# A change to a kernel

A Trainium2 kernel in raw Bass. Each change is traced through the code before it is run; then its result is given, and at the end why.

## The inputs

From the reference program:

~~~python
kernel_name = 'mk_hybrid_d1_jaxref_r8_fd46b3'
~~~

The reference program's inputs, by name, type and shape:

~~~text
L0_attn_a_X: float32 [1, 2048, 128]
L0_attn_a_Wq: float32 [4, 128, 128]
L0_attn_a_Wk: float32 [4, 128, 128]
L0_attn_a_Wv: float32 [4, 128, 128]
L0_attn_a_Wg: float32 [4, 128, 128]
L0_attn_a_Wo: float32 [4, 128, 128]
L0_attn_a_W1: float32 [4, 128, 256]
L0_attn_a_W2: float32 [4, 256, 128]
L0_attn_a_ln_scale: float32 [128]
L0_attn_a_ln_bias: float32 [128]
L0_attn_a_gn_scale: float32 [4, 128]
L0_attn_a_gn_bias: float32 [4, 128]
L0_attn_b_conv_w: float32 [128, 1, 4]
L0_attn_b_conv_b: float32 [128]
L0_attn_b_qk_w: float32 [256, 128]
L0_attn_b_v_w: float32 [256, 128]
L0_attn_b_g_w: float32 [256, 128]
L0_attn_b_g_b: float32 [256]
L0_attn_b_o_w: float32 [128, 256]
L0_attn_b_ln_g: float32 [128]
L0_attn_b_ln_b: float32 [128]
L0_attn_b_freqs: float32 [16, 16]
L0_attn_b_gamma: float32 [16, 1, 1]
L0_ffn_gate_w: float32 [8, 128]
L0_ffn_shared_gate: float32 [256, 128]
L0_ffn_shared_up: float32 [256, 128]
L0_ffn_shared_down: float32 [128, 256]
L0_ffn_r_gate: float32 [8, 256, 128]
L0_ffn_r_up: float32 [8, 256, 128]
L0_ffn_r_down: float32 [8, 128, 256]
~~~

## The kernel

This version passes the check below. Parts that the changes do not touch are left out, as marked.

~~~python
from contextlib import ExitStack
import numpy as np
import concourse.bass as bass
from concourse import mybir
ALU = mybir.AluOpType
ACT = mybir.ActivationFunctionType
AX = mybir.AxisListType
F32 = mybir.dt.float32
I32 = mybir.dt.int32
P = 128
T = 2048
NCH = T // P
D = 128
LAYERS, HEADS, DH, FA = 4, 8, 16, 256
QUARTER = HEADS // 2
GROUPS = NCH // 2
# ... lines 17 to 22 stand in the diff
STEP_SCALE = (3 / 8) ** 0.2
SEED_SCALE = -(STEP_SCALE / 2) ** (1 / 3)
SEED = float(0x5F3759DF) + float(np.log2(-SEED_SCALE)) * 2.0 ** 23 - 2.0 ** 31 + 30000.0
def routing_tables():
    earlier = (np.arange(P)[:, None] < np.arange(P)[None, :]).astype(np.float32)
    ones = np.ones((P, P), np.float32)
    rows = [EXPERTS - np.arange(EXPERTS), np.arange(TILES),
            (np.arange(EXPERTS * NCH) % NCH != 0)]
    return np.concatenate([earlier, ones] + [np.tile(r.astype(np.float32)[None], (P, 1)) for r in rows], 1)
def retention_tables():
    gam = (np.float32(1.0) - np.exp(np.linspace(np.log(1 / 32), np.log(1 / 64), HEADS))
           .astype(np.float32)).astype(np.float64)
    inv = (np.float32(1.0) / np.power(np.float32(10000.0), np.arange(0, DH, 2, dtype=np.float32)
                                      / np.float32(DH))).astype(np.float32)
    ang = (np.arange(T, dtype=np.float32)[:, None] * inv[None, :]).astype(np.float64)
    cos, sin = np.cos(ang), np.sin(ang)
    i = np.arange(T) % P
    up = gam[None, :] ** i[:, None]
    down = gam[None, :] ** (-i[:, None].astype(np.float64))
    ct = np.zeros((T, 2, HEADS, DH // 2, 2))
    st = np.zeros((T, 2, HEADS, DH // 2, 2))
# ... lines 44 to 47 left out
    rot = np.stack([ct.reshape(NCH, P, 256), st.reshape(NCH, P, 256)], 0)
    rot = np.ascontiguousarray(rot.transpose(2, 0, 1, 3)).astype(np.float32)
    head = np.arange(D) // DH
    hm = (head[:, None] % QUARTER == np.arange(QUARTER)[None, :]).astype(np.float32)
    block = (head[:, None] == head[None, :]).astype(np.float32)
    causal = (np.arange(P)[:, None] <= np.arange(P)[None, :]).astype(np.float32)
    dec = np.repeat((gam[head] ** P)[:, None], NCH, 1)
    dec[:, NCH - 1] = 0.0
    eye = np.eye(P, dtype=np.float32)
    small = np.concatenate([eye, causal, block, hm, dec, routing_tables()], 1).astype(np.float32)
    return rot, np.ascontiguousarray(small)
def wait(eng, sem, value):
    if isinstance(value, int) and value <= 0:
        return
    eng.wait_ge(sem, value)
def spread(ap, axis, n):
    shape = list(ap.shape)
    shape[axis] = n
    return ap.broadcast_to(shape)
def build(nc, a, outs):
    ctx = ExitStack()
    with ctx:
        def sb(name, shape, dt=F32):
            return ctx.enter_context(nc.sbuf_tensor(name, shape, dt))
        def sem(name):
            return ctx.enter_context(nc.semaphore(name))
        xin = sb("xin", [P, NCH, D])
        resid = sb("resid", [P, NCH, D])
        stats = sb("next_stats", [P, NCH, 6])
        small = sb("small", [P, 5 * P + QUARTER + NCH + EXPERTS + TILES + EXPERTS * NCH])
        eye, causal, block = small[:, 0:P], small[:, P:2 * P], small[:, 2 * P:3 * P]
        headmask = small[:, 3 * P:3 * P + QUARTER]
        decay = small[:, 3 * P + QUARTER:3 * P + QUARTER + NCH]
        banks = ctx.enter_context(nc.psum_tensor("banks", [P, 8, 512], F32))
        at = 3 * P + QUARTER + NCH
        route = {}
        for name, n in (("earlier", P), ("ones", P), ("rev", EXPERTS), ("tile_no", TILES),
                        ("restart", EXPERTS * NCH)):
            route[name] = small[:, at:at + n]
            at += n
        ffn_w = {
            "gate": sb("gate_sb", [P, EXPERTS]),
            "s_gu": sb("s_gu_sb", [P, 4, P]),
# ... lines 91 to 104 stand in the diff
              "o": sb("o_sb", [P, 2, D]), "g_b": sb("g_b_sb", [P, 2]), "conv_w": sb("conv_w_sb", [P, 4]),
              "conv_b": sb("conv_b_sb", [P, 1]), "ln_g": sb("ln_g_sb", [P, D]),
# ... lines 107 to 117 stand in the diff
    yield
    eng.wait_ge(chain, n)
    eng.tensor_tensor(tmp, y, y, ALU.mult).then_inc(chain, 1)
    yield
# ... lines 122 to 139 left out
    eng.scalar_tensor_tensor(out=out, in0=tmp, scalar=5 * STEP_SCALE ** 4, in1=y, op0=ALU.add,
                             op1=ALU.mult).then_inc(done, 1)
def rsqrt(*args):
    for _ in rsqrt_steps(*args):
# ... lines 144 to 150 stand in the diff
        def sb(name, shape, dt=F32):
            return ctx.enter_context(nc.sbuf_tensor(name, shape, dt))
        def sem(name):
            return ctx.enter_context(nc.semaphore(name))
# ... lines 155 to 162 left out
        stats = sb("stats", [P, 4, 6])
# ... lines 164 to 178 left out
        qk = sb("qk", [P, RING, 2, 2, D])
        qkT = sb("qkT", [P, RING, 2, 2, P])
        qexp = sb("qexp", [P, 2, 2, QUARTER, P])
        ve = sb("ve", [P, RING, 2, 4, 2, 2, DH])
        th = sb("th", [P, RING, 2, D])
        gate = sb("gate", [P, RING, 2, D])
        gs = sb("gs", [P, RING, 2, D])
        gb = sb("gb", [P, RING, 2, D])
# ... lines 187 to 189 left out
        yT = sb("yT", [P, 2, P])
        yc = sb("yc", [P, RING, 2, D])
        sq = sb("sq", [P, 2, D])
        gyT = sb("gyT", [P, 2, P])
# ... lines 194 to 205 stand in the diff
            "v_mean", "v_centred",
            "qkT_sb", "qexp_act", "att_raw", "yT_sb", "yc_sb", "sq_ready", "gyT_sb", "xzT_sb", "v_sb",
            "h_sb", "hT_sb",
            "rot_sum", "att_masked_rest", "gsb_ready",
# ... lines 210 to 215 left out
        def pair(t, g):
            p2 = (g & (GROUPS - 1)) * 2
            return t[:, bass.ds(p2, 2), :]
        def layer(g):
            return (g >> 3) & (LAYERS - 1)
        LAG = 7
        def run(step):
            def go(eng):
                for t in range(STEPS + LAG):
                    step(t, t % RING, lambda n: 0 <= t - n < STEPS)
            return go
        with nc.Block() as blk:
            @blk.sync
            def _(sp):
                x_by_chunk = a["X"].rearrange("b (c p) d -> p (b c) d", p=P)
                sp.dma_start(xin[:, 0:EARLY], x_by_chunk[:, 0:EARLY]).then_inc(s["loaded_early_x"], 16)
                sp.dma_start(small[:], a["small"]).then_inc(loaded_small, 16)
                for n, name in enumerate(("Wq", "Wk", "Wv", "Wg")):
                    sp.dma_start(wqkvg[:, 0, n, :], a[name][0]).then_inc(s["loaded_first"], 16)
                for at in range(EARLY, NCH, 4):
                    sp.dma_start(rot[:, :, at:at + 4], a["rot"][:, :, at:at + 4]).then_inc(s["loaded_w"], 16)
                for n, name in enumerate(("Wq", "Wk", "Wv", "Wg")):
                    sp.dma_start(wqkvg[:, 1:, n, :], a[name][1:].rearrange("l c d -> c l d")) \
                      .then_inc(s["loaded_w"], 16)
                sp.dma_start(wo[:], a["Wo"].rearrange("l c d -> c l d")).then_inc(s["loaded_w"], 16)
                sp.dma_start(w1[:], a["W1"].rearrange("l c f -> c l f")).then_inc(s["loaded_w"], 16)
                sp.dma_start(w2[:], a["W2"].rearrange("l (f c) d -> c l f d", c=P)).then_inc(s["loaded_w"], 16)
                sp.dma_start(ffn_w["gate"][:], a["gateT"]).then_inc(loaded_ffn, 16)
# ... lines 244 to 251 stand in the diff
                   .then_inc(s["loaded_first"], 16)
                act.dma_start(lnsb[:, 1:2], a["ln_bias"].rearrange("(c o) -> c o", o=1)) \
                   .then_inc(s["loaded_first"], 16)
                act.dma_start(xin[:, EARLY:], a["X"].rearrange("b (c p) d -> p (b c) d", p=P)[:, EARLY:]) \
                   .then_inc(loaded_x, 16)
                act.dma_start(rot[:, :, 0:EARLY], a["rot"][:, :, 0:EARLY]).then_inc(s["loaded_early_rot"], 16)
                for dst, name in ((gns, "gn_scale"), (gnb, "gn_bias")):
                    act.dma_start(dst[:], a[name].partition_broadcast(P)).then_inc(s["loaded_w"], 16)
                act.wait_ge(s["loaded_first"], 16 * N_FIRST)
                def raw_scores(g, c):
                    wait(act, s["y_ready"], 2 * g + c - 1)
                    wait(act, s["att_ready"], 2 * g + c + 1)
                    act.activation(att[:, c, HALF:HEADS], b_att[:, HALF:HEADS], ACT.Copy) \
                       .then_inc(s["att_raw"], 1)
                def step(t, u, on):
                    if on(4):
                        g, v = t - 4, (u - 4) % RING
                        wait(act, s["gyt_ready"], g - 3)
                        wait(act, s["ytok_ready"], g + 1)
                        act.activation(yc[:, v].rearrange("p a b -> p (a b)"), b_y[:, 0:256], ACT.Copy) \
                           .then_inc(s["yc_sb"], 1)
                    if on(2):
                        g, v = t - 2, (u - 2) % RING
                        wait(act, s["qkt_ready"], g + 1)
                        wait(act, s["y_ready"], 2 * g - 6)
                        act.activation(qkT[:, v].rearrange("p a b c -> p (a b c)"), b_t, ACT.Copy) \
                           .then_inc(s["qkT_sb"], 1)
                    if on(2):
                        g, v = t - 2, (u - 2) % RING
                        wait(act, s["qkT_sb"], g + 1)
                        wait(act, s["att_ready"], 2 * g - 2)
                        for hd in range(QUARTER):
                            ins = act.activation(qexp[:, v % 2, :, hd, :], qkT[:, v, 0], ACT.Copy,
                                                 scale=headmask[:, hd:hd + 1])
                        ins.then_inc(s["qexp_act"], 1)
                    if on(7):
# ... lines 288 to 290 left out
                        act.activation(hT[:].rearrange("p a b -> p (a b)"), b_t, ACT.Copy) \
# ... lines 292 to 304 left out
                    if on(3):
# ... lines 306 to 308 left out
                        act.activation(yT[:].rearrange("p a b -> p (a b)"), b_y[:, 0:256], ACT.Copy) \
                           .then_inc(s["yT_sb"], 1)
                    if on(5):
# ... lines 312 to 314 left out
                        act.activation(gyT[:].rearrange("p a b -> p (a b)"), b_xz[:, 0:256], ACT.Copy) \
                           .then_inc(s["gyT_sb"], 1)
                    if on(4):
                        g, v = t - 4, (u - 4) % RING
# ... lines 319 to 321 left out
                    if on(0):
# ... lines 323 to 326 left out
                        for c in range(2):
                            src = b_vg[:, 256 * c:256 * c + D].rearrange("p (q j d) -> p q j d", q=4, j=2)
                            dst = ve[:, v, c].rearrange("p q e j d -> p q (e j) d")[:, :, 0:4:3, :]
                            act.activation(dst, src, ACT.Copy)
# ... lines 331 to 339 left out
                           .then_inc(s["h_sb"], 1)
                run(step)(act)
            @blk.gpsimd
# ... lines 343 to 349 stand in the diff
                    pool.tensor_tensor(att[:, c, HALF:HEADS], att[:, c, HALF:HEADS],
# ... lines 351 to 356 stand in the diff
                        pool.wait_ge(s["loaded_w"], 16 * N_W)
                        pool.tensor_scalar(gns[:], gns[:], 0.5, None, ALU.mult).then_inc(s["halved"], 1)
                        pool.tensor_scalar(gnb[:], gnb[:], 0.5, None, ALU.mult).then_inc(s["halved"], 1)
                        pool.wait_ge(s["halved"], 2)
                    if on(2):
                        g, v = t - 2, (u - 2) % RING
                        wait(pool, s["gate_ready"], g + 1)
                        wait(pool, s["gy_ready"], g - 3)
                        for dst, tab in ((gs, gns), (gb, gnb)):
                            row = spread(tab[:, bass.ds(layer(g), 1), :], 1, 2)
                            ins = pool.tensor_tensor(dst[:, v], gate[:, v], row, ALU.mult)
                        ins.then_inc(s["gsb_ready"], 1)
                    if on(1):
                        g, v = t - 1, (u - 1) % RING
                        wait(pool, s["rot_ready"], g + 1)
                        wait(pool, s["kv_ready"], g - 3)
                        wait(pool, s["qkt_ready"], g - 3)
                        pool.tensor_tensor(qk[:, v].rearrange("p a b c -> p (a b c)"),
                                           cosq[:].rearrange("p a b -> p (a b)"),
                                           sinq[:].rearrange("p a b -> p (a b)"), ALU.add) \
                            .then_inc(s["rot_sum"], 1)
                    if on(2):
                        masked(t - 2, 0)
                run(step)(pool)
            @blk.tensor
            def _(pe):
                pe.wait_ge(s["loaded_first"], 16 * N_FIRST)
                pe.wait_ge(loaded_small, 16)
                pe.wait_ge(s["zeroed"], 2)
                def scores(g, v, c):
# ... lines 387 to 389 left out
                    for hh in range(2):
                        rows = slice(64 * hh, 64 * hh + 64)
                        ins = pe.matmul(b_att[:, 4 * hh:4 * hh + 4, :], qkT[rows, v, 1, c],
                                        qexp[rows, v % 2, c], start=True, stop=True)
# ... lines 394 to 410 left out
                def step(t, u, on):
                    w = (u - 3) % RING
                    if isinstance(t, int) and t == 5:
                        pe.wait_ge(s["loaded_w"], 16 * N_W)
# ... lines 415 to 424 left out
                    if on(7):
# ... lines 426 to 428 left out
                        for n in range(4):
                            ins = pe.transpose(b_t[:, n * P:n * P + P],
                                               h[:, n // 2, (n % 2) * P:(n % 2) * P + P], eye)
# ... lines 432 to 435 left out
                    if on(7):
# ... lines 437 to 443 left out
                        for c in range(2):
                            for f in range(2):
                                ins = pe.matmul(b_sum[:, c * P:c * P + P], hT[:, 2 * c + f],
                                                w2[:, bass.ds(layer(g), 1), f, :], start=(f == 0),
# ... lines 448 to 521 left out
            def _(dve):
# ... lines 523 to 539 left out
                def normalise_input(part, lo, hi):
                    dve.wait_ge(s["start_rs"], part + 1)
# ... lines 542 to 545 left out
                    dve.wait_ge(s["resid_init"], part + 1)
                def centre_values(part, lo, hi):
# ... lines 548 to 550 left out
                    dve.wait_ge(s["v_mean"], part + 1)
# ... lines 552 to 558 left out
                dve.wait_ge(s["loaded_early_x"], 16)
                input_statistics(0, 0, EARLY, 2)
                normalise_input(0, 0, EARLY)
                dve.wait_ge(s["zeroed"], 2)
                dve.wait_ge(s["loaded_first"], 16 * N_FIRST)
                centre_values(0, 0, 1)
                def masked(g, c):
                    wait(dve, s["y_ready"], 2 * g + c - 1)
                    wait(dve, s["att_ready"], 2 * g + c + 1)
                    dve.tensor_tensor(att[:, c, 0:HALF], b_att[:, 0:HALF],
                                      spread(causal.unsqueeze(1), 1, HALF), ALU.mult).then_inc(s["att_masked"], 1)
# ... lines 570 to 609 left out
                def step(t, u, on):
                    if isinstance(t, int) and t == 1:
                        dve.wait_ge(loaded_x, 16)
                        input_statistics(1, EARLY, NCH, 2 + 3 + RS_LINKS)
                        dve.wait_ge(loaded_small, 16)
                        dve.wait_ge(s["loaded_early_rot"], 16)
                    if isinstance(t, int) and t == EARLY // 2:
                        normalise_input(1, EARLY, NCH)
                        dve.wait_ge(s["loaded_w"], 16 * N_W)
# ... lines 619 to 640 left out
                    if on(6):
                        for c in range(2):
                            ins = dve.bn_stats(stats[:, 2 + c],
                                               resid[:, bass.ds(((t - 6) & 7) * 2 + c, 1), :])
# ... lines 645 to 652 left out
                    if hi > lo:
                        for n in range(lo, hi):
                            ins = dve.bn_aggr(mv[:, n], stats[:, n])
# ... lines 656 to 669 left out
                    if on(1):
                        next(newton)
                        gates(t - 1, (u - 1) % RING)
# ... lines 673 to 675 left out
                    if hi > lo:
                        wait(dve, s["xzt_ready"], t)
                        for n in range(lo, hi):
                            g = t if n < 2 else t - 6
                            ins = dve.tensor_scalar(xz[:, n], resid[:, bass.ds((g & 7) * 2 + n % 2, 1), :],
# ... lines 681 to 685 left out
                    if on(5):
                        g, yv = t - 5, yc[:, v5].rearrange("p c (a d) -> p (c a) d", d=DH)
                        dve.tensor_tensor(yv, yv, spread(rs[:, 4:20].unsqueeze(2), 2, DH), ALU.mult) \
# ... lines 689 to 705 left out
                    if isinstance(t, int) and t >= STEPS:
                        for g in ([GROUPS - LAG - 1] if t == STEPS else []) + [GROUPS - LAG + t - STEPS]:
                            dve.wait_ge(s["x_next"], STEPS - GROUPS + g + 1)
                            p2 = slice(2 * g, 2 * g + 2)
                            dve.tensor_tensor(xin[:, p2], xin[:, p2], resid[:, p2], ALU.add) \
                               .then_inc(s["joined"], 1)
                            dve.wait_ge(s["joined"], g + 1)
                            for c in range(2 * g, 2 * g + 2):
                                dve.bn_stats(out_stats[:, c], xin[:, c])
                run(step)(dve)
def ffn_semaphores(nc, ctx):
    names = ("ones_set", "aggr_done", "rs_chain", "rs_ready", "xn_ready", "xnT_psum",
             "xnT_ready", "logits_ready", "route_chain", "hot_ready", "ranks_ready", "slot_ready",
             "expert_ready", "top_ready", "score_tanh", "xs_ready", "gate_psum", "up_psum", "gate_silu", "hs_ready",
             "shared_ready", "shared_added", "scattered", "xt_psum", "xtT_ready",
             "gu_ready", "silr_ready", "hr_ready", "y_psum", "yt_ready",
# ... lines 722 to 736 stand in the diff
        def sb(name, shape, dt=F32):
            return ctx.enter_context(nc.sbuf_tensor(f"ffn{call}_{name}", shape, dt))
        mv = sb("mv", [P, NCH, 2])
        var, vy, vt, rs = (sb(n, [P, NCH]) for n in ("var", "vy", "vt", "rs"))
        xn = sb("xn", [P, NCH, D])
        xnT = sb("xnT", [P, NCH, P])
        top_logit = sb("top_logit", [P, NCH])
        tied = sb("tied", [P, NCH, EXPERTS])
        first = sb("first", [P, NCH])
        hot = sb("hot", [P, EXPERTS, NCH])
        upto = sb("upto", [P, EXPERTS, NCH])
        place = sb("place", [P, EXPERTS, NCH])
        ntiles, tiles_upto, tiles_before, all_one = (sb(n, [P, EXPERTS]) for n in
                                                     ("ntiles", "tiles_upto", "tiles_before", "all_one"))
        slot_f = sb("slot_f", [P, NCH])
        slot = sb("slot", [P, NCH], mybir.dt.uint32)
        past = sb("past", [P, TILES, EXPERTS])
# ... lines 754 to 772 stand in the diff
                    step(t, t % RING, t // RING, lambda lag: 0 <= t - lag < TILES)
            return go
        with nc.Block() as blk:
            @blk.sync
            def _(sp):
                if tables:
                    tables.load(sp)
# ... lines 780 to 790 stand in the diff
                        sp.wait_ge(s["added"], b + 1)
                        part = slice(BLK * b, BLK * b + BLK)
                        sp.dma_start(rows[:, part], x[:, part]).then_inc(s["out_stored"], 16)
                    sp.wait_ge(s["out_stored"], 16 * NCH // BLK)
            @blk.gpsimd
            def _(pool):
                pool.memset(all_one[:], 1.0).then_inc(s["ones_set"], 1)
# ... lines 798 to 824 stand in the diff
                    act.wait_ge(s["xnT_psum"], b + 1)
                    act.activation(xnT[:, 4 * b:4 * b + 4].rearrange("p a b -> p (a b)"), banks[:, b, :],
                                   ACT.Copy).then_inc(s["xnT_ready"], 1)
                act.wait_ge(s["top_ready"], 1)
                act.activation(score[:], top_logit[:], ACT.Tanh, scale=0.5).then_inc(s["score_tanh"], 1)
                for b in range(NCH // BLK):
                    act.wait_ge(s["gate_psum"], b + 1)
                    wait(act, s["hs_ready"], b)
# ... lines 833 to 839 stand in the diff
                        wait(act, s["gu_ready"], t - 1)
                        act.activation(xtT[:, v], banks[:, v, 0:P], ACT.Copy).then_inc(s["xtT_ready"], 1)
                    if on(1):
                        j, v = t - 1, (u + 1) % 2
                        wait(act, s["gu_ready"], j + 1)
# ... lines 845 to 861 stand in the diff
                        ins = pe.transpose(banks[:, b, (c % 4) * P:(c % 4) * P + P], xn[:, c], eye)
                    ins.then_inc(s["xnT_psum"], 1)
                def logits(b):
                    pe.wait_ge(s["xnT_ready"], b + 1)
                    for c in range(4 * b, 4 * b + 4):
                        ins = pe.matmul(banks[:, 4, c * EXPERTS:(c + 1) * EXPERTS], xnT[:, c], w["gate"][:],
                                        start=True, stop=True)
                    ins.then_inc(s["logits_ready"], 1)
                def shared_half(b, first, freed, done):
                    wait(pe, s[freed], b)
                    rhs = xnT[:, BLK * b:BLK * b + BLK].rearrange("p a b -> p (a b)")
# ... lines 873 to 888 left out
                def shared_down(b):
                    pe.wait_ge(s["hs_ready"], b + 1)
                    wait(pe, s["shared_added"], b)
                    for c in range(BLK):
# ... lines 893 to 898 left out
                pe.matmul(banks[:, 5, 0:P], route["earlier"], hot2, start=True, stop=True)
                pe.matmul(banks[:, 5, P:2 * P], route["ones"], hot2, start=True, stop=True) \
                  .then_inc(s["ranks_ready"], 1)
                shared_up(0)
                for b in range(NCH // BLK):
                    if b + 1 < NCH // BLK:
                        shared_gate(b + 1)
                        shared_up(b + 1)
                    shared_down(b)
                pe.wait_ge(s["shared_added"], NCH // BLK)
# ... lines 909 to 917 stand in the diff
                        wait(pe, s["wt_rest"], j + 1)
                        wait(pe, s["xtT_ready"], j + 1)
                        wait(pe, s["hr_ready"], j - 1)
                        for n in range(4):
                            ins = pe.matmul(banks[:, 2 + v, n * P:n * P + P],
                                            wt[:, (u - 1) % RING, n * P:n * P + P], xtT[:, v],
                                            start=True, stop=True)
                        ins.then_inc(s["gu_ready"], 1)
                    if on(2):
                        j, v = t - 2, u % 2
                        wait(pe, s["yt_ready"], j - 1)
                        wait(pe, s["hr_ready"], j + 1)
                        for f in range(2):
                            ins = pe.matmul(banks[:, 4 + v, 0:P], hr[:, v, f * P:f * P + P],
                                            wt[:, (u - 2) % RING, 2 * FE + f * D:2 * FE + f * D + D],
                                            start=(f == 0), stop=(f == 1))
                        ins.then_inc(s["y_psum"], 1)
                run(step)(pe)
            @blk.vector
            def _(dve):
                for c in range(NCH):
                    ins = dve.bn_aggr(mv[:, c], stats[:, c])
# ... lines 940 to 945 left out
                for c in range(NCH):
                    dve.tensor_scalar(xn[:, c], x[:, c], mv[:, c, 0:1], rs[:, c:c + 1],
# ... lines 948 to 953 left out
                if tables:
                    tables.angle(dve)
                rev = route["rev"]
                logits = banks[:, 4, 0:NCH * EXPERTS].rearrange("p (c e) -> p c e", e=EXPERTS)
# ... lines 958 to 960 left out
                link(dve.tensor_tensor(tied[:], logits, spread(top_logit[:].unsqueeze(2), 2, EXPERTS),
                                       ALU.is_equal))
                link(dve.tensor_tensor(tied[:], tied[:], spread(rev.unsqueeze(1), 1, NCH), ALU.mult))
                link(dve.tensor_reduce(first[:], tied[:], AX.X, ALU.max))
                dve.tensor_tensor(hot[:], spread(first[:].unsqueeze(1), 1, EXPERTS),
                                  spread(rev.unsqueeze(2), 2, NCH), ALU.is_equal).then_inc(s["hot_ready"], 1)
# ... lines 967 to 972 left out
                def shared_add(b):
                    dve.wait_ge(s["shared_ready"], b + 1)
                    part = x[:, BLK * b:BLK * b + BLK]
                    dve.tensor_tensor(part, part, banks[:, 6, :].rearrange("p (c d) -> p c d", c=BLK),
# ... lines 977 to 984 stand in the diff
                dve.wait_ge(s["ranks_ready"], 1)
                within, total = banks[:, 5, 0:P], banks[:, 5, P:2 * P]
                up2, pl2 = upto[:].rearrange("p e c -> p (e c)"), place[:].rearrange("p e c -> p (e c)")
                link(dve.tensor_tensor_scan(up2, route["restart"], total, 0.0, ALU.mult, ALU.add))
# ... lines 989 to 996 left out
                link(dve.scalar_tensor_tensor(out=place[:], in0=spread(tiles_before[:].unsqueeze(2), 2, NCH),
# ... lines 998 to 1000 left out
                dve.tensor_copy(slot[:], slot_f[:]).then_inc(s["slot_ready"], 1)
                for b in range(1, NCH // BLK):
                    scaled(b)
                shared_hidden(0)
                link(dve.tensor_tensor(past[:], spread(route["tile_no"].unsqueeze(2), 2, EXPERTS),
                                       spread(tiles_upto[:].unsqueeze(1), 1, TILES), ALU.is_ge))
                link(dve.tensor_reduce(expert_f[:], past[:], AX.X, ALU.add))
                dve.tensor_scalar(expert_of[:], expert_f[:], float(EXPERTS - 1), None, ALU.min) \
                   .then_inc(s["expert_ready"], 1)
                dve.wait_ge(s["expert_ready"], 1)
                for b in range(NCH // BLK):
                    if b + 1 < NCH // BLK:
                        shared_hidden(b + 1)
                        if tables and b == 0:
                            tables.last_decays(dve)
                        elif tables:
                            tables.whole_turns(dve, b - 1)
                    elif tables:
                        tables.whole_turns(dve, 2)
                    shared_add(b)
                def step(t, u, k, on):
# ... lines 1022 to 1028 stand in the diff
                        wait(dve, s["silr_ready"], j + 1)
                        wait(dve, s["y_psum"], j - 1)
                        dve.tensor_tensor(hr[:, v], silr[:, v], banks[:, 2 + v, FE:2 * FE], ALU.mult) \
                           .then_inc(s["hr_ready"], 1)
                    if on(2):
                        j, v, r = t - 2, u % 2, (u - 2) % RING
                        wait(dve, s["y_psum"], j + 1)
                        wait(dve, stored[r], j // RING * 16)
                        dve.tensor_copy(yt[:, r], banks[:, 4 + v, 0:P]).then_inc(s["yt_ready"], 1)
                run(step)(dve)
                if tables:
                    tables.inverse(dve)
# ... lines 1041 to 1047 stand in the diff
                        for c in range(BLK * b, BLK * b + BLK):
                            dve.bn_stats(stats[:, c], x[:, c])
def oscillator(nc, a, x, stats, eye, banks, w, tabs, ffn_sems):
    NB, W = 4, T // 4
# ... lines 1052 to 1054 left out
    ctx = ExitStack()
    with ctx:
        def sb(name, shape, dt=F32):
            return ctx.enter_context(nc.sbuf_tensor("osc_" + name, shape, dt))
# ... lines 1059 to 1061 left out
        xn = sb("xn", [P, NCH, D])
        xT = sb("xT", [P, 3 + T])
        xc = sb("xc", [P, T])
# ... lines 1065 to 1068 left out
        qT = sb("qT", [P, HALF, 1 + T])
# ... lines 1070 to 1075 left out
        one = sb("one", [P, W])
# ... lines 1077 to 1079 left out
        on = sb("on", [P, 2, 4, D])
        s = {n: ctx.enter_context(nc.semaphore(f"osc_{n}")) for n in (
            "edges", "aggr_done", "rs_chain", "rs_ready", "xn_ready", "xt_psum", "xT_ready",
# ... lines 1083 to 1086 left out
            "halved")}
        RL = RS_LINKS
        def affine(eng, b):
            eng.wait_ge(s["on_ready"], b + 1)
            row = lambda n: spread(w[n][:].unsqueeze(1), 1, 4)
# ... lines 1092 to 1094 left out
        with nc.Block() as blk:
            @blk.gpsimd
            def _(pool):
                pool.memset(xT[:, 0:3], 0.0).then_inc(s["edges"], 1)
                pool.memset(qT[:, :, 0:1], 0.0).then_inc(s["edges"], 1)
                pool.memset(one[:], 1.0).then_inc(s["edges"], 1)
                pool.tensor_scalar(w["g_b"][:], w["g_b"][:], 0.5, None, ALU.mult).then_inc(s["halved"], 1)
                for k in range(4):
                    pool.tensor_scalar(taps[:, k], eye, w["conv_w"][:, k:k + 1], None, ALU.mult) \
                        .then_inc(s["taps_ready"], 1)
                def keys(b):
                    pool.wait_ge(s["qT_ready"], b + 1)
                    wait(pool, s["sum_chain"], b - 1)
                    blk_t = slice(W * b, W * b + W)
# ... lines 1109 to 1122 left out
                clear_ffn_semaphores(pool, ffn_sems)
            @blk.scalar
            def _(act):
                act.wait_ge(s["edges"], 3)
                act.wait_ge(s["halved"], 1)
                def transposed(b):
                    act.wait_ge(s["xt_psum"], b + 1)
                    act.activation(xT[:, 3 + W * b:3 + W * b + W], banks[:, XT_BANKS[b], :], ACT.Copy) \
# ... lines 1131 to 1172 left out
            def _(pe):
# ... lines 1174 to 1183 left out
                def transposes(b):
# ... lines 1185 to 1187 left out
                    ins.then_inc(s["xt_psum"], 1)
# ... lines 1189 to 1260 left out
            def _(dve):
# ... lines 1262 to 1345 left out
                def add_out(b):
                    dve.wait_ge(s["affine"], 2 * b + 2)
                    part = x[:, 4 * b:4 * b + 4]
                    dve.tensor_tensor(part, part, on[:, b % 2], ALU.add).then_inc(s["out_ready"], 1)
# ... lines 1350 to 1367 left out
class OscillatorTables:
    def __init__(self, nc, a, tabs, weights, sem, scratch):
        self.nc, self.a, self.weights = nc, a, weights
        self.cos, self.dec, self.rdec = tabs["cos"], tabs["dec"], tabs["rdec"]
        def sb(name, shape):
            return scratch.enter_context(nc.sbuf_tensor(name, shape, F32))
        self.times, self.turns = sb("times", [P, T]), sb("turns", [P, 2, T])
        self.flat = sb("flat", [P, 256])
        self.rows = [nc.dram_tensor(f"power_rows{n}", (16, T), F32).ap() for n in range(2)]
        self.rows_out, self.flat_in, self.inverted, self.inverse_out, self.spread_in = (
            sem("tab_" + n) for n in ("rows_out", "flat_in", "inverted", "inverse_out", "spread_in"))
# ... lines 1379 to 1385 left out
    def load(self, sp):
# ... lines 1387 to 1397 left out
        for f in range(2):
            sp.dma_start(self.rows[0][8 * f:8 * f + 8, :], self.dec[0:P:DH, f, :]).then_inc(self.rows_out, 16)
        sp.wait_ge(self.rows_out, 32)
        sp.dma_start(self.flat[:], self.rows[0].rearrange("h (b t) -> (h b) t", t=256)) \
          .then_inc(self.flat_in, 16)
    def load_inverse(self, sp):
# ... lines 1404 to 1407 left out
        for f in range(2):
            for h in range(8):
                sp.dma_start(self.rdec[DH * h:DH * h + DH, f, :],
                             self.rows[1][8 * f + h, :].partition_broadcast(DH)).then_inc(self.spread_in, 16)
    LOADS = 12
    DOUBLINGS, BY_POOL = 11, 9
    def decays(self, pool):
# ... lines 1415 to 1417 left out
        pool.wait_ge(self.loaded, 16 * self.LOADS)
# ... lines 1419 to 1439 left out
    def angle(self, dve):
        cos = self.cos
        dve.wait_ge(self.loaded, 16 * self.LOADS)
        for f in range(2):
            self.link(dve, dve.tensor_scalar(cos[:, f], self.times[:], self.freqs[:, f:f + 1], None, ALU.mult))
    def whole_turns(self, dve, part):
        cos, turns = self.cos, self.turns
        if part == 0:
            self.link(dve, dve.tensor_scalar(turns[:], cos[:], float(np.pi / 2), 1 / (2 * np.pi), ALU.add,
                                             ALU.mult))
        elif part == 1:
# ... lines 1451 to 1472 left out
NAMES = ("X", "Wq", "Wk", "Wv", "Wg", "Wo", "W1", "W2", "ln_scale", "ln_bias", "gn_scale", "gn_bias")
def kernel(**inputs):
# ... lines 1475 to 1478 left out
    arrays = {n: np.ascontiguousarray(inputs["L0_attn_a_" + n]) for n in NAMES}
    arrays["rot"], arrays["small"] = retention_tables()
    arrays["gateT"] = np.ascontiguousarray(inputs["L0_ffn_gate_w"].T)
    sh = [np.asarray(inputs["L0_ffn_shared_" + n]) for n in ("gate", "up", "down")]
    ro = [np.asarray(inputs["L0_ffn_r_" + n]) for n in ("gate", "up", "down")]
    arrays["s_gu"] = np.ascontiguousarray(np.concatenate([sh[0], sh[1]], 0).T).reshape(D, 4, P)
    arrays["s_down"] = np.ascontiguousarray(sh[2].T.reshape(2, P, D).transpose(1, 0, 2))
    up = np.concatenate([ro[0], ro[1]], 1).transpose(2, 0, 1)
    down = ro[2].transpose(0, 2, 1).reshape(EXPERTS, 2, P, D).transpose(2, 0, 1, 3)
    arrays["routed"] = np.ascontiguousarray(np.concatenate([up, down.reshape(P, EXPERTS, 2 * D)], 2))
    b = {n: inputs["L0_attn_b_" + n] for n in ("qk_w", "v_w", "g_w", "g_b", "o_w", "conv_w", "conv_b",
                                               "ln_g", "ln_b", "freqs", "gamma")}
    arrays["o_qk"] = np.ascontiguousarray(b["qk_w"].T)
    arrays["o_v"] = np.ascontiguousarray(b["v_w"].T).reshape(D, 2, P)
    arrays["o_g"] = np.ascontiguousarray(b["g_w"].T).reshape(D, 2, P)
    arrays["o_o"] = np.ascontiguousarray(b["o_w"].T.reshape(2, P, D).transpose(1, 0, 2))
    arrays["o_conv_w"] = np.ascontiguousarray(b["conv_w"].reshape(D, 4))
    arrays["o_g_b"] = np.ascontiguousarray(b["g_b"].reshape(2, P).T)
    for n in ("conv_b", "ln_g", "ln_b"):
# ... lines 1498 to 1503 stand in the diff
    out = nc.dram_tensor("out", (1, T, D), F32, kind="ExternalOutput").ap()
    build(nc, aps, out)
    r = run_bass_kernel_spmd(nc, [{"in_" + n: v for n, v in arrays.items()}], core_ids=[0])
    return r.results[0]["out"]
~~~

## The check

Each version is built for the chip and then run in the instruction-level simulator with its race detector on. The run must end, and the outputs must be finite and agree with the reference within bounds. A version can fail by a data race, a semaphore race, a deadlock, NaN or inf, wrong values, a read of memory that it has not written, or a refusal by the build. The simulator fills memory that was never written with NaN and refuses most reads of bytes that still belong to an earlier tile.

## Change 1, to the kernel above

~~~diff
--- before.py
+++ after.py
@@ -17,6 +17,8 @@
 STEPS = LAYERS * GROUPS
 EPS = 1e-5
 RING = 4
+ROW = D + 1
+XT_RING = 8
 EXPERTS, FE = 8, 256
 TILES = NCH + EXPERTS
 ROUND = 12582912.0
@@ -91,14 +93,15 @@
             "s_down": sb("s_down_sb", [P, 2, D]),
             "routed": sb("routed_sb", [P, EXPERTS, 2 * FE + 2 * D]),
         }
-        rows_in = nc.dram_tensor("rows_in", (TILES * P, D), F32).ap()
-        rows_out = nc.dram_tensor("rows_out", (TILES * P, D), F32).ap()
+        token_ids = sb("token_ids", [P, NCH + TILES], I32)
+        rows_in = [nc.dram_tensor(f"rows_in{n}", (TILES * P, ROW), F32).ap() for n in range(2)]
+        rows_back = nc.dram_tensor("rows_back", (T + TILES * P, D), F32).ap()
         ffn_sems = ffn_semaphores(nc, ctx)
         loaded_x = sem("loaded_x")
         loaded_small = sem("loaded_small")
         loaded_ffn = sem("loaded_ffn")
         retention(nc, a, xin, resid, stats, (eye, causal, block, headmask, decay), small, banks,
-                  loaded_x, loaded_small, ffn_w, rows_in, loaded_ffn)
+                  loaded_x, loaded_small, ffn_w, rows_in, token_ids, loaded_ffn)
         tabs = {"cos": sb("cos_tab", [P, 2, T]), "dec": sb("dec_tab", [P, 2, T]),
                 "rdec": sb("rdec_tab", [P, 2, T])}
         ow = {"qk": sb("qk_sb", [P, 256]), "v": sb("v_sb", [P, 2, P]), "g": sb("g_sb", [P, 2, P]),
@@ -107,11 +110,11 @@
               "ln_b": sb("ln_b_sb", [P, D])}
         with ExitStack() as scratch:
             tables = OscillatorTables(nc, a, tabs, ow, sem, scratch)
-            ffn(nc, 0, xin, stats, ffn_w, rows_in, rows_out, eye, route, banks, loaded_ffn, ffn_sems,
-                tables, None)
+            ffn(nc, 0, xin, stats, ffn_w, rows_in, rows_back, token_ids, eye, route, banks, loaded_ffn,
+                ffn_sems, tables, None)
         oscillator(nc, a, xin, stats, eye, banks, ow, tabs, ffn_sems)
-        ffn(nc, 1, xin, stats, ffn_w, rows_in, rows_out, eye, route, banks, loaded_ffn, ffn_sems,
-            None, outs)
+        ffn(nc, 1, xin, stats, ffn_w, rows_in, rows_back, token_ids, eye, route, banks, loaded_ffn,
+            ffn_sems, None, outs)
 def rsqrt_steps(eng, v, y, tmp, chain, count, done, out):
     n = count + 1
     eng.tensor_scalar(y.bitcast(I32), v.bitcast(I32), -0.5, SEED, ALU.mult, ALU.add).then_inc(chain, 1)
@@ -144,7 +147,7 @@
         pass
 RS_LINKS = 7
 def retention(nc, a, xin, resid, out_stats, consts, small, banks, loaded_x, loaded_small, ffn_w, rows_in,
-              loaded_ffn):
+              token_ids, loaded_ffn):
     eye, causal, block, headmask, decay = consts
     ctx = ExitStack()
     with ctx:
@@ -194,12 +197,12 @@
         h = sb("h", [P, 2, FA])
         hT = sb("hT", [P, 4, P])
         vmean = sb("vmean", [P, LAYERS, HEADS])
-        zero_rows = sb("zero_rows", [P, TILES, D])
+        zero_rows = sb("zero_rows", [P, TILES, ROW])
         b_qk, b_vg = banks[:, 0, :], banks[:, 1, :]
         b_att = banks[:, 2:4, :].rearrange("p b (h n) -> p (b h) n", n=P)
         b_y, b_sum, b_xz, b_t = banks[:, 4, :], banks[:, 5, :], banks[:, 6, :], banks[:, 7, :]
         s = {n: sem(n) for n in (
-            "loaded_early_x", "loaded_early_rot", "loaded_first", "loaded_w", "zeroed", "halved",
+            "loaded_early_x", "loaded_early_rot", "loaded_first", "loaded_w", "loaded_ids", "zeroed", "halved",
             "start_chain", "start_rs", "resid_init",
             "qk_ready", "vg_ready", "qkt_ready", "att_ready", "kv_ready", "y_ready", "ytok_ready",
             "gyt_ready", "wo_ready", "xzt_ready", "w1_ready", "ht_ready", "w2_ready",
@@ -244,8 +247,11 @@
                 sp.dma_start(ffn_w["s_gu"][:], a["s_gu"]).then_inc(loaded_ffn, 16)
                 sp.dma_start(ffn_w["s_down"][:], a["s_down"]).then_inc(loaded_ffn, 16)
                 sp.dma_start(ffn_w["routed"][:], a["routed"]).then_inc(loaded_ffn, 16)
-                sp.wait_ge(s["zeroed"], 3)
-                sp.dma_start(rows_in.rearrange("(j p) d -> p j d", p=P), zero_rows[:]).then_inc(loaded_ffn, 16)
+                sp.dma_start(token_ids[:], a["token_ids"]).then_inc(s["loaded_ids"], 16)
+                sp.wait_ge(s["zeroed"], 4)
+                for rows in rows_in:
+                    sp.dma_start(rows.rearrange("(j p) d -> p j d", p=P), zero_rows[:]) \
+                      .then_inc(loaded_ffn, 16)
             @blk.scalar
             def _(act):
                 act.dma_start(lnsb[:, 0:1], a["ln_scale"].rearrange("(c o) -> c o", o=1)) \
@@ -343,7 +349,7 @@
             def _(pool):
                 pool.memset(ve[:], 0.0).then_inc(s["zeroed"], 1)
                 pool.memset(state[:], 0.0).then_inc(s["zeroed"], 1)
-                pool.memset(zero_rows[:], 0.0).then_inc(s["zeroed"], 1)
+                pool.memset(zero_rows[:, :, 0:D], 0.0).then_inc(s["zeroed"], 1)
                 pool.wait_ge(loaded_small, 16)
                 def masked(g, c):
                     wait(pool, s["att_raw"], 2 * g + c + 1)
@@ -351,6 +357,11 @@
                                        spread(causal.unsqueeze(1), 1, HALF), ALU.mult) \
                         .then_inc(s["att_masked_rest"], 1)
                 def step(t, u, on):
+                    if t == 4:
+                        pool.wait_ge(s["loaded_ids"], 16)
+                        pool.tensor_copy(zero_rows[:, :, D:ROW].bitcast(I32),
+                                         token_ids[:, NCH:].unsqueeze(2)) \
+                            .then_inc(s["zeroed"], 1)
                     if on(3):
                         masked(t - 3, 1)
                     if isinstance(t, int) and t == 2:
@@ -722,15 +733,17 @@
              "added", "out_stored", "wt_ready", "wt_rest")
     one = {n: ctx.enter_context(nc.semaphore("ffn_" + n)) for n in names}
     ring = {n: [ctx.enter_context(nc.semaphore(f"ffn_{n}{r}")) for r in range(RING)]
-            for n in ("x_loaded", "stored", "gathered")}
+            for n in ("stored", "gathered")}
+    ring["x_loaded"] = [ctx.enter_context(nc.semaphore(f"ffn_x_loaded{r}")) for r in range(XT_RING)]
     return {"one": one, **ring}
 def clear_ffn_semaphores(pool, sems):
     for name, one in sems["one"].items():
         if name != "scattered":
             pool.sem_clear(one)
-    for one in sems["x_loaded"] + sems["stored"]:
+    for one in sems["x_loaded"] + sems["stored"] + sems["gathered"]:
         pool.sem_clear(one)
-def ffn(nc, call, x, stats, w, rows_in, rows_out, eye, route, banks, loaded_ffn, sems, tables, outs):
+def ffn(nc, call, x, stats, w, rows_in, rows_back, token_ids, eye, route, banks, loaded_ffn, sems, tables,
+        outs):
     BLK = 4
     ctx = ExitStack()
     with ctx:
@@ -754,19 +767,20 @@
         expert_f = sb("expert_f", [P, TILES])
         expert_of = sb("expert_of", [P, TILES], I32)
         score = sb("score", [P, NCH])
-        xs = sb("xs", [P, NCH, D])
+        xs = sb("xs", [P, NCH, ROW])
         sil = sb("sil", [P, 2, 512])
         hs = sb("hs", [P, 2, 2, 512])
         s, x_loaded, stored, gathered = (sems[n] for n in ("one", "x_loaded", "stored", "gathered"))
-        xt = sb("xt", [P, RING, D])
+        xt = sb("xt", [P, XT_RING, ROW])
         xtT = sb("xtT", [P, 2, P])
         wt = sb("wt", [P, RING, 2 * FE + 2 * D])
         silr = sb("silr", [P, 2, FE])
         hr = sb("hr", [P, 2, FE])
         yt = sb("yt", [P, RING, D])
         yg = sb("yg", [P, NCH, D])
-        POOL_COLS = 320
-        LAG = 3
+        ACT_COLS = 512
+        LAG = 2
+        LOADS = 6
         def run(step):
             def go(eng):
                 for t in range(TILES + LAG):
@@ -780,11 +794,19 @@
                 sp.wait_ge(s["scattered"], 16 * NCH * (call + 1))
                 def step(t, u, k, on):
                     if on(0):
-                        wait(sp, s["xt_psum"], t - RING + 1)
-                        sp.dma_start(xt[:, u], rows_in[t * P:t * P + P, :]).then_inc(x_loaded[u], 16)
+                        v = t % XT_RING
+                        if t >= XT_RING:
+                            sp.wait_ge(stored[u], (t - XT_RING) // RING * 16 + 16)
+                        sp.dma_start(xt[:, v], rows_in[call][t * P:t * P + P, :]).then_inc(x_loaded[v], 16)
                 run(step)(sp)
                 if tables:
                     tables.load_inverse(sp)
+                for r in range(RING):
+                    sp.wait_ge(stored[r], 16 * TILES // RING)
+                by_chunk = rows_back[0:T].rearrange("(c p) d -> p c d", p=P)
+                for b in range(NCH // BLK):
+                    part = slice(BLK * b, BLK * b + BLK)
+                    sp.dma_start(yg[:, part], by_chunk[:, part]).then_inc(gathered[b], 16)
                 if outs is not None:
                     rows = outs.rearrange("b (c p) d -> p (b c) d", p=P)
                     for b in range(NCH // BLK):
@@ -798,27 +820,18 @@
                 if tables:
                     tables.decays(pool)
                 pool.wait_ge(s["slot_ready"], 1)
-                pool.wait_ge(loaded_ffn, 16 * 5)
+                pool.wait_ge(loaded_ffn, 16 * LOADS)
                 for c in range(NCH):
                     pool.wait_ge(s["xs_ready"], c // BLK + 1)
                     pool.indirect_dma_start(
-                        rows_in, bass.IndirectOffsetOnAxis(ap=slot[:, c:c + 1], axis=0),
+                        rows_in[call], bass.IndirectOffsetOnAxis(ap=slot[:, c:c + 1], axis=0),
                         xs[:, c], None).then_inc(s["scattered"], 16)
-                pool.wait_ge(s["expert_ready"], 1)
-                def step(t, u, k, on):
-                    if on(0):
-                        e = pool.value_load(expert_of[0:1, t:t + 1], min_val=0, max_val=EXPERTS - 1)
-                        wait(pool, s["y_psum"], t - RING + 1)
-                        part = w["routed"][:, bass.ds(e, 1), 0:POOL_COLS]
-                        pool.tensor_copy(wt[:, u, 0:POOL_COLS], part) \
-                            .then_inc(s["wt_ready"], 1)
-                run(step)(pool)
-                for r in range(RING):
-                    pool.wait_ge(stored[r], 16 * TILES // RING)
-                for c in range(NCH):
+                for j in range(TILES):
+                    pool.wait_ge(s["yt_ready"], j + 1)
+                    token = xt[:, j % XT_RING, D:ROW].bitcast(mybir.dt.uint32)
                     pool.indirect_dma_start(
-                        yg[:, c], None, rows_out,
-                        bass.IndirectOffsetOnAxis(ap=slot[:, c:c + 1], axis=0)).then_inc(gathered[c // BLK], 16)
+                        rows_back, bass.IndirectOffsetOnAxis(ap=token, axis=0),
+                        yt[:, j % RING], None).then_inc(stored[j % RING], 16)
             @blk.scalar
             def _(act):
                 for b in range(NCH // 4):
@@ -833,7 +846,13 @@
                     act.activation(sil[:].rearrange("p a b -> p (a b)"),
                                    banks[:, 0:2, :].rearrange("p a b -> p (a b)"), ACT.Silu) \
                        .then_inc(s["gate_silu"], 1)
+                act.wait_ge(s["expert_ready"], 1)
                 def step(t, u, k, on):
+                    if on(0):
+                        e = act.value_load(expert_of[0:1, t:t + 1], min_val=0, max_val=EXPERTS - 1)
+                        wait(act, s["y_psum"], t - RING + 1)
+                        act.activation(wt[:, u, 0:ACT_COLS], w["routed"][:, bass.ds(e, 1), 0:ACT_COLS],
+                                       ACT.Copy).then_inc(s["wt_ready"], 1)
                     if on(0):
                         v = u % 2
                         act.wait_ge(s["xt_psum"], t + 1)
@@ -845,17 +864,12 @@
                         wait(act, s["hr_ready"], j - 1)
                         act.activation(silr[:, v], banks[:, 2 + v, 0:FE], ACT.Silu) \
                            .then_inc(s["silr_ready"], 1)
-                    if on(3):
-                        j = t - 3
-                        wait(act, s["yt_ready"], j + 1)
-                        act.dma_start(rows_out[j * P:j * P + P, :], yt[:, j % RING]) \
-                           .then_inc(stored[j % RING], 16)
                 run(step)(act)
                 if tables:
                     tables.sine(act)
             @blk.tensor
             def _(pe):
-                pe.wait_ge(loaded_ffn, 16 * 5)
+                pe.wait_ge(loaded_ffn, 16 * LOADS)
                 def transposes(b):
                     for c in range(4 * b, 4 * b + 4):
                         pe.wait_ge(s["xn_ready"], c + 1)
@@ -909,9 +923,9 @@
                 def step(t, u, k, on):
                     if on(0):
                         v = u % 2
-                        wait(pe, x_loaded[u], k * 16 + 16)
+                        wait(pe, x_loaded[t % XT_RING], t // XT_RING * 16 + 16)
                         wait(pe, s["xtT_ready"], t - 1)
-                        pe.transpose(banks[:, v, 0:P], xt[:, u], eye).then_inc(s["xt_psum"], 1)
+                        pe.transpose(banks[:, v, 0:P], xt[:, t % XT_RING, 0:D], eye).then_inc(s["xt_psum"], 1)
                     if on(1):
                         j, v = t - 1, (u + 1) % 2
                         wait(pe, s["wt_ready"], j + 1)
@@ -977,8 +991,9 @@
                                       ALU.add).then_inc(s["shared_added"], 1)
                 def scaled(b):
                     part = slice(BLK * b, BLK * b + BLK)
-                    dve.tensor_tensor(xs[:, part], xn[:, part], spread(score[:, part].unsqueeze(2), 2, D),
+                    dve.tensor_tensor(xs[:, part, 0:D], xn[:, part], spread(score[:, part].unsqueeze(2), 2, D),
                                       ALU.mult).then_inc(s["xs_ready"], 1)
+                dve.tensor_copy(xs[:, :, D:ROW].bitcast(I32), token_ids[:, 0:NCH].unsqueeze(2))
                 dve.wait_ge(s["score_tanh"], 1)
                 link(dve.tensor_scalar(score[:], score[:], 0.5, 0.5, ALU.mult, ALU.add))
                 scaled(0)
@@ -1022,7 +1037,7 @@
                     if on(0):
                         e = dve.value_load(expert_of[0:1, t:t + 1], min_val=0, max_val=EXPERTS - 1)
                         wait(dve, s["y_psum"], t - RING + 1)
-                        dve.tensor_copy(wt[:, u, POOL_COLS:], w["routed"][:, bass.ds(e, 1), POOL_COLS:]) \
+                        dve.tensor_copy(wt[:, u, ACT_COLS:], w["routed"][:, bass.ds(e, 1), ACT_COLS:]) \
                            .then_inc(s["wt_rest"], 1)
                     if on(1):
                         j, v = t - 1, (u + 1) % 2
@@ -1041,7 +1056,7 @@
                     tables.finish(dve)
                 for b in range(NCH // BLK):
                     part = slice(BLK * b, BLK * b + BLK)
-                    dve.wait_ge(gathered[b], 16 * BLK * (call + 1))
+                    dve.wait_ge(gathered[b], 16)
                     dve.tensor_tensor(x[:, part], x[:, part], yg[:, part], ALU.add).then_inc(s["added"], 1)
                     if call == 0:
                         dve.wait_ge(s["added"], b + 1)
@@ -1498,6 +1513,7 @@
         arrays["o_" + n] = b[n]
     arrays["freqs"] = np.ascontiguousarray(b["freqs"].reshape(2, P).T)
     arrays["gamma"] = np.ascontiguousarray(np.repeat(b["gamma"].reshape(-1), DH).reshape(2, P).T)
+    arrays["token_ids"] = np.arange(T + TILES * P, dtype=np.int32).reshape(-1, P).T.copy()
     arrays["times"] = np.arange(T, dtype=np.float32)
     aps = {n: nc.dram_tensor("in_" + n, v.shape, mybir.dt.from_np(v.dtype), kind="ExternalInput").ap()
            for n, v in arrays.items()}
~~~

### Trace

1. Hunks in order.
- Constants: `ROW` = 129, `XT_RING` = 8.
- `build`: new SBUF `token_ids` [128, 40] int32; `rows_in` becomes two DRAM tensors (3072, 129); `rows_out` becomes `rows_back` (5120, 128).
- Calls and the `retention` signature pass the new names.
- `zero_rows` widens to [128, 24, 129]; new semaphore `loaded_ids`.
- SP: loads `token_ids`, waits `zeroed` >= 4, fills both `rows_in`.
- Pool: memset of columns 0:128 only; at t == 4 a copy of ids into column 128.
- Semaphores: `x_loaded` has 8 members; `gathered` is cleared.
- `ffn` buffers: `xs`, `xt` widen to 129, `xt` has 8 slots; `ACT_COLS` 512, `LAG` 2, `LOADS` 6.
- SP: the `xt` load waits on `stored`; plain loads of `yg` from `rows_back`.
- Pool: weight copy and gather removed; indirect scatter of `yt` added.
- ACT: weight copy added, store removed.
- PE: `LOADS`, the 8-slot ring.
- DVE: id column of `xs`, `ACT_COLS`, `gathered` >= 16.
- Host: the `token_ids` array.

2. Ids. `arange(5120).reshape(-1, P).T` gives `token_ids[p, n]` = 128n + p, shape (128, 40). Columns 0..15 are tokens 0..2047; columns 16..39 are 2048..5119, inside `rows_back`. Padding row (j, p) targets 2048 + 128j + p, so every index in one scatter is unique, which the Trainium skill, "DMA: Bandwidth & Descriptors", requires. `by_chunk` reads only rows 0:2048; each token is routed to one slot, so each of those rows is written once per call.

3. `zeroed` and `loaded_ffn`. Three memsets give 3, the t == 4 copy gives 4; all are Pool increments, and SP waits for 4, the full count. The memset writes columns 0:128, the copy column 128: disjoint, and together the whole tile. Does SP's late wait block anything? Pool at t == 2 needs `loaded_w`, whose DMAs SP issues earlier and ACT before its own first wait, and `loaded_ids` is issued before the wait. No cycle. `loaded_ffn`: gate, s_gu, s_down, routed, two fills = 6 x 16 = 96 = `16 * LOADS`. The operands are SBUF int32, legal for GpSimd; the column sits at 512 + 516j bytes, a multiple of 4.

4. SP load of `xt[:, v]`, v = t % 8. Earlier readers of the slot: PE's transpose of tile t-8 and Pool's scatter of tile t-8, which reads the id column. The wait is `stored[u]` >= (t-8)//4*16 + 16. t = 8: `stored[0]` >= 16, tile 0. t = 12: `stored[0]` >= 32, tile 4. t = 23: `stored[3]` >= 64, the fourth increment of tiles 3, 7, 11, 15, so tile 15. The removed `xt_psum` wait is covered: scatter(t-8) follows `yt_ready`, `y_psum`, and so the transpose.
Can a later scatter meet these waits? At t = 8, could tile 4's increments mix with tile 0's? Scatter 4 waits `yt_ready` >= 5, and DVE's copy of tile 4 waits `stored[0]` >= 16 (`j // RING * 16`). One scatter per semaphore is in flight, so the value 16 belongs to tile 0 alone.

5. `x_loaded`. PE waits `x_loaded[t % 8]` >= t//8*16 + 16: t = 0 gives 16, t = 8 gives 32, t = 23 gives 48 on member 7. Load t+8 is issued only after scatter t, which follows PE's wait at t. Pool's read of the id column follows load j through transpose, `y_psum` and `yt_ready` >= j+1.

6. `yg`. SP waits `stored[r]` >= 16*24//4 = 96, six tiles each, then issues four loads, one per `gathered[b]`; DVE waits 16. `clear_ffn_semaphores` resets `gathered` in the oscillator, between the calls, so the second call starts from 0. `LAG` = 2 gives t = 0..25, and `on(2)` reaches j = 23. In call 1 the rewrites of `rows_back` come after call 0's reads, which DVE awaited. `rows_in[1]` is fresh, so padding rows keep their own ids.

7. ACT weight copy. It keeps Pool's two waits, `expert_ready` and `y_psum` >= t-3, which frees `wt[:, u]` from tile t-4 (both matmul groups; the gate group precedes on PE, where matmuls complete in order). Columns 0:512 from ACT and 512:768 from DVE cover 2*256 + 2*128. `routed` is loaded: `expert_ready` follows PE's logits, after PE's `loaded_ffn` wait. Deadlock? ACT step t waits for PE's `on(2)` of tile t-4, at PE step t-2, which needs only ACT work of earlier steps. ACT's step 0 waits `xt_psum` after the copy; PE's `wt_ready` wait comes one step later. No cycle.

8. The new `dve.tensor_copy(xs[:, :, D:ROW].bitcast(I32), token_ids[:, 0:NCH]...)` carries no increment. Its read: `token_ids` landed in the previous block, observed by Pool. Its values are below 2^24, so an fp32 datapath keeps them exact. Its reader: the scatter of `xs[:, c]`, which waits `slot_ready` >= 1 and `xs_ready` >= c//4+1, both incremented by later DVE instructions. Do those cover it? The Trainium skill, "PSUM — Partial Sum Buffer", states that the VectorE queue is strict FIFO and that an engine-attached increment fires on completion; "VectorE: DVE Perf Modes" warns that back-to-back same-engine reads can be stale, and that one intervening DVE op removes this. Here at least the `score` op and `scaled(0)` lie between, and the reader is a DMA behind their semaphores. `scaled` writes columns 0:128, disjoint from column 128. Neighbours: a single-input copy, all operands start at partition 0. Closed by `pool.wait_ge(s["xs_ready"], ...)`.

9. Finiteness. Small integers viewed as fp32 are subnormals, not NaN. PE transposes only `xt[..., 0:D]`. Padding rows are zeros and yield finite outputs. Unwritten parts of `rows_back`: none among those read. `xs[:, c]` is 129 contiguous elements matching the row of `rows_in`.

10. Space per partition. Growth: `token_ids` 160 bytes, `zero_rows` 96, `xs` 64, `xt` 8*516 - 2048 = 2080. In call 0 that is about 2.3 KiB. Known residents there: xin and resid 16 KiB, small about 3.2, ffn weights about 27, tabs 48, `times`/`turns`/`flat` 25, ow about 5, ffn locals about 8*4 + 12 + 12 + 4 + 10 = 70; roughly 195 KiB against about 208. It fits with more than 5 KiB left, on the printed lines. Semaphores: five more, about 150 at most, of the 256 on the core, of which some are reserved; some lists are left out.

11. Bank 0/1 reuse and the shared-expert phase keep their waits: PE's `shared_added` wait and `xtT_ready` >= t-1 are untouched. The removed Pool tail waits on `stored` reappear on SP. Every DMA of the block is awaited by some engine before the end.

12. Weighing. No count disagrees, no cycle is found, and every read has a writer. The riskiest new access is the index read of `xt[:, j % XT_RING, D:ROW]` against the reload eight tiles later, closed by `sp.wait_ge(stored[u], (t - XT_RING) // RING * 16 + 16)`; next is the unincremented id copy of step 8. The version is expected to pass.

Verdict before the run: it passes the check (chance of passing: 77 in 100).

### Result

The version failed with a semaphore race.

~~~text
SemaphoreRace: Pool (I-12148) drains, which waits for semaphore $134 ffn_stored0 to reach 192, the software DGE's count for the DMAs it queued on it, but the semaphore is at 96 after being decremented or cleared without a dma_reset: on hardware Pool is still waiting (dma_reset the semaphore before clearing it).
~~~

## Trying a fix

The message names `ffn_stored0`: the software DGE has queued 192 on it, while the semaphore holds 96. Each member of `stored` takes 24 / 4 = 6 scatters per call, 6 x 16 = 96, and 192 over two calls. The change moved these increments from `act.dma_start` to `pool.indirect_dma_start`, which sets off the fault: `clear_ffn_semaphores` still clears `stored` between the calls, but the software count runs on, so Pool's drain waits for 192. `scattered`, also incremented by Pool's DMAs, is exempt and waits on `call + 1`. `gathered` now belongs to SP's DMAs, so its clear may stay. A repair must leave `stored` uncleared and raise all three printed waits on it by 96 in call 1. This follows the kernel's own pattern, where a reset would need another instruction.

~~~diff
--- before.py
+++ after.py
@@ -741,5 +741,5 @@
         if name != "scattered":
             pool.sem_clear(one)
-    for one in sems["x_loaded"] + sems["stored"] + sems["gathered"]:
+    for one in sems["x_loaded"] + sems["gathered"]:
         pool.sem_clear(one)
 def ffn(nc, call, x, stats, w, rows_in, rows_back, token_ids, eye, route, banks, loaded_ffn, sems, tables,
@@ -782,4 +782,5 @@
         LAG = 2
         LOADS = 6
+        STORED = 16 * TILES // RING * call
         def run(step):
             def go(eng):
@@ -797,5 +798,5 @@
                         v = t % XT_RING
                         if t >= XT_RING:
-                            sp.wait_ge(stored[u], (t - XT_RING) // RING * 16 + 16)
+                            sp.wait_ge(stored[u], STORED + (t - XT_RING) // RING * 16 + 16)
                         sp.dma_start(xt[:, v], rows_in[call][t * P:t * P + P, :]).then_inc(x_loaded[v], 16)
                 run(step)(sp)
@@ -803,5 +804,5 @@
                     tables.load_inverse(sp)
                 for r in range(RING):
-                    sp.wait_ge(stored[r], 16 * TILES // RING)
+                    sp.wait_ge(stored[r], STORED + 16 * TILES // RING)
                 by_chunk = rows_back[0:T].rearrange("(c p) d -> p c d", p=P)
                 for b in range(NCH // BLK):
@@ -1049,5 +1050,5 @@
                         j, v, r = t - 2, u % 2, (u - 2) % RING
                         wait(dve, s["y_psum"], j + 1)
-                        wait(dve, stored[r], j // RING * 16)
+                        wait(dve, stored[r], STORED + j // RING * 16)
                         dve.tensor_copy(yt[:, r], banks[:, 4 + v, 0:P]).then_inc(s["yt_ready"], 1)
                 run(step)(dve)
~~~

`STORED` is 0 in call 0 and 96 in call 1, so the semaphore ends at 192, the count in the message. In call 1 DVE's first waits, at 96, hold already; SP's reload of tile 8 waits 112 and its tail 192. Each scatter still follows DVE's wait for the previous one on its member. No space is added. The remaining risk is a use of `stored` in a left-out line, or wrong output values hidden by this failure; both look unlikely. Chance of passing: 88 in 100.

The patched version passed the check.

The pass confirms that an uncleared `stored`, with `STORED` added to its three printed waits, agrees with the software DGE's count through both calls; it was not run on a chip. The patch cures the fault: nothing of the change is given up. The sentence "A repair must leave `stored` uncleared" is too strict: the message names another repair, a `dma_reset` of the semaphore before the clear, which was not tried. `x_loaded` and `gathered`, fed by SP's `dma_start`, rightly stay in the clear. No run tested the offsets apart from the dropped clear.

## Why change 1 failed

The deciding rule comes from the message: a Pool drain waits for the software DGE's own count of the DMAs queued on a semaphore, and a clear without a `dma_reset` leaves that count standing.

Before the change ACT's `act.dma_start` fed `stored`, so the clear met no such count. `gathered`, which Pool's DMAs fed then, was absent from the cleared list and awaited at `16 * BLK * (call + 1)`. The message says that on hardware Pool would still be waiting; a chip was not run.

The trace in hindsight. Step 6 visited the clear for one semaphore only: "`clear_ffn_semaphores` resets `gathered` in the oscillator, between the calls, so the second call starts from 0." No step asked whether `stored`, on the same line, could still be cleared once Pool's DMAs incremented it. Step 4 ran its waits on `stored` for one call and did not say what the second call starts from.

The diff showed the swap: `gathered` went to SP and joined the clear, while `stored` went to Pool and stayed in it.

The numbers of steps 4 and 5 recount correctly (16, 32, 64; 16, 32, 48). Step 12's "No count disagrees" is false. The unincremented id copy, ranked second there, is unchanged in the patched version, and the simulator accepted it.

To carry over. When a change moves the DMAs that increment a semaphore onto Pool's queue, look up every `sem_clear` of that semaphore. If later Pool DMAs increment the same semaphore again, one cure is a `dma_reset` before each clear; another is to leave the semaphore uncleared and let its later waits count the earlier calls' increments too.
